# A change to a kernel

A Trainium2 kernel in raw Bass for eight cores. Each change is traced through the code before it is run; then its result is given, and at the end why.

## The inputs

The reference program's inputs, by name, type and shape, before any split over the cores:

~~~text
L0_attn_x: float32 [1, 8192, 2048]
L0_attn_Wq: float32 [2048, 2048]
L0_attn_Wk: float32 [512, 2048]
L0_attn_Wv: float32 [512, 2048]
L0_attn_Wo: float32 [2048, 2048]
L0_ffn_W_router: float32 [2048, 8]
L0_ffn_W_gate: float32 [2048, 5504]
L0_ffn_W_up: float32 [2048, 5504]
L0_ffn_W_down: float32 [5504, 2048]
L0_ffn_sA_gate: float32 [2048, 8]
L0_ffn_sB_gate: float32 [8, 5504]
L0_ffn_sA_up: float32 [2048, 8]
L0_ffn_sB_up: float32 [8, 5504]
L0_ffn_sA_down: float32 [5504, 8]
L0_ffn_sB_down: float32 [8, 2048]
L0_ffn_A_gate: float32 [8, 2048, 8]
L0_ffn_B_gate: float32 [8, 8, 5504]
L0_ffn_A_up: float32 [8, 2048, 8]
L0_ffn_B_up: float32 [8, 8, 5504]
L0_ffn_A_down: float32 [8, 5504, 8]
L0_ffn_B_down: float32 [8, 8, 2048]
L0_ffn_expert_bias: float32 [8]
~~~

## The kernel

This version passes the check below. Parts that the changes do not touch are left out, as marked.

~~~python
import numpy as np
import ml_dtypes
from contextlib import ExitStack
import concourse.bass as bass
import concourse.mybir as mybir
from concourse.bass_utils import run_bass_kernel_spmd
F32 = mybir.dt.float32
F16 = mybir.dt.float16
BF16 = mybir.dt.bfloat16
AF = mybir.ActivationFunctionType
ALU = mybir.AluOpType
AX = mybir.AxisListType
BF = ml_dtypes.bfloat16
D = 2048
NT = 8192
NCORE = 8
TPC = NT // NCORE
NMY = TPC // 128
NH = 16
NKV = 4
HD = 128
DFF = 5504
NDFF = DFF // 128
NCB = D // 128
NBLK = NT // 512
NKJ = NKV * NBLK
QG = [(0, 0), (0, 1), (1, 0), (3, 0), (2, 0)]
NQJ = 4 * len(QG)
NJ = NKJ + NQJ
NU = 2 * NH
GS = [3] * 10 + [2] + [3] * 10 + [2]
G0 = [sum(GS[:g]) for g in range(len(GS))]
NG = len(GS)
NTOT = NU * NG
NP = 6
NCH = 11
AJ = ([(w, 4 * b + t) for w in "kv" for b in range(2) for t in range(4)]
      + [(w, 4 * b + t) for b in range(2, NBLK) for w in "kv" for t in range(4)]
      + [("q", NKJ + q) for q in range(NQJ)])
AN = {job: n for n, job in enumerate(AJ)}
HJ = [(p, t) for p in range(2, 8) for t in range(4)]
HU = list(range(8)) + list(range(9, 25))
HG = {g: 2 if g == 10 else 1 for g in range(3, 18)}
HG0 = {g: 2 if g in (8, 10, 12) else 1 for g in range(5, 18)}
RMS_EPS = float(np.finfo(np.float32).eps)
LN_EPS = 1e-5
SCALE = HD ** -0.5
SHIFT = -5.0
CONST = 8320
KC = 10368
KSQ = KC + 4096
MBE = KSQ + 2048
SVB = MBE + 8192
VTMP = SVB + 2048
QST = VTMP + 2048
VNST = QST + 2048
XS = VNST + 1024
XT = XS + 8192
WK = XT + 6 * 4096
WV = WK + 16384
KTR = WV + 16384
VR = KTR + 65536
VNT = WV + 8192
ACCB = XS
YT3 = ACCB + 3 * 3072
PB = YT3 + 8192
C_SM = XS - 1024
X2A = ACCB
X20 = WK + 16384
C_TOK = X2A + 8192
X2B = PB
XN2B = PB + 8192
SGB = XN2B + 4096
HIDB = KTR
HIDC = VR
XN2T = KTR + 32768
RUP = VR + 32768
VBG = RUP + NCB * 152 * 2
VBU = VR + 49152
VBD = VBU + DFF * 2
WGU = [KC, X2A, KC + 8192]
WDP = [XN2B, XS - 1024 - 4096, YT3, YT3 + 4096, RUP, RUP + 4096, RUP + 8192, RUP + 12288, KC, KC + 8192, X2A]
X2R = [XN2T + NMY * 1536 * 2, X2B, VBU]
GU = [(0, 0), (1, 0), (2, 0), (0, 1), (1, 1), (2, 1)] + [(n, nh) for n in range(3, NDFF) for nh in range(2)]
NGU = len(GU)
class Tally:
    def __init__(self):
        self.n = 0
    def up(self):
        self.n += 1
        return 1
def build():
    nc = bass.Bass("TRN2", target_bir_lowering=False, dynamic_dma_scratch_size=8192)
    xT = nc.dram_tensor("xT", [NBLK, 128, NCB * 512], F32, kind="ExternalInput").ap()
    x_my = nc.dram_tensor("x_my", [TPC, D], F32, kind="ExternalInput").ap()
    wq_g = nc.dram_tensor("wq_g", [4, 128, 4 * D], F32, kind="ExternalInput").ap()
    wk_r = nc.dram_tensor("wk_r", [128, NCB * 512], F32, kind="ExternalInput").ap()
    wv_r = nc.dram_tensor("wv_r", [128, NCB * 512], F32, kind="ExternalInput").ap()
    woT = nc.dram_tensor("woT", [D, D], F32, kind="ExternalInput").ap()
    wg_r = nc.dram_tensor("wg_r", [NDFF, 128, D], F32, kind="ExternalInput").ap()
    wu_r = nc.dram_tensor("wu_r", [NDFF, 128, D], F32, kind="ExternalInput").ap()
    wd_r = nc.dram_tensor("wd_r", [4, 128, NDFF * 512], F32, kind="ExternalInput").ap()
    rup = nc.dram_tensor("rup", [128, NCB * 152], F32, kind="ExternalInput").ap()
    vbg = nc.dram_tensor("vbg", [72, DFF], F32, kind="ExternalInput").ap()
    vbu = nc.dram_tensor("vbu", [72, DFF], F32, kind="ExternalInput").ap()
    udn = nc.dram_tensor("udn", [128, NDFF * 72], F32, kind="ExternalInput").ap()
    vbd = nc.dram_tensor("vbd", [72, D], F32, kind="ExternalInput").ap()
    ebias = nc.dram_tensor("ebias", [128, 8], F32, kind="ExternalInput").ap()
    eye = nc.dram_tensor("eye", [128, 128], BF16, kind="ExternalInput").ap()
    out = nc.dram_tensor("out", [TPC, D], F32, kind="ExternalOutput").ap()
    qtd = nc.dram_tensor("qtd", [TPC, D], BF16, kind="Internal").ap()
    kd = nc.dram_tensor("kd", [NT, 512], BF16, kind="Internal").ap()
    x2d = nc.dram_tensor("x2d", [TPC, D], F32, kind="Internal").ap()
    ctx = ExitStack()
    def at(name, shape, dt, off):
        return nc.alloc_sbuf_tensor_at(name, shape, dt, offset=off)
    def ps(st, name, shape, dt):
        return st.enter_context(nc.psum_tensor(name, shape, dt))
    def sem(name):
        return ctx.enter_context(nc.semaphore(name))
    bump = [CONST]
    def small(name, shape, dt, size):
        t = at(name, shape, dt, bump[0])
        bump[0] += (size + 31) // 32 * 32
        assert bump[0] <= KC
        return t
# ... lines 127 to 143 left out
    ebias_sb = small("ebias_sb", [128, 8], F32, 32)
    kc = [at(f"kc{i}", [128, 512], F32, o) for i, o in enumerate([KC, KC + 2048, MBE])]
    ksq = [at(f"ksq{i}", [128, 512], BF16, KSQ + 1024 * i) for i in range(2)]
    khat = [at(f"khat{i}", [128, 512], BF16, MBE + 2048 + 1024 * i) for i in range(4)]
# ... lines 148 to 154 left out
    xsq = [at(f"xsq{i}", [128, 1024], BF16, KTR + 16384 + 4096 + 2048 * i) for i in range(2)]
    xt = [at(f"xt{i}", [128, 2048], BF16, o) for i, o in enumerate(
        [XT + 8192, XT + 12288, XT + 16384, XT + 20480, XT, XT + 4096, XS, XS + 4096])]
    wk_sb = at("wk_sb", [128, NCB * 512], BF16, WK)
    wv_sb = at("wv_sb", [128, NCB * 512], BF16, WV)
    wq_sb = [at(f"wq{i}", [128, 4 * D], BF16, o) for i, o in enumerate([KTR + 32768, KTR + 49152, WK, KTR + 16384])]
    vnT_sb = at("vnT_sb", [128, NKV * TPC], BF16, VNT)
    KT_sb = at("KT_sb", [128, NKV * NT], BF16, KTR)
# ... lines 163 to 168 left out
    P_sb = [at(f"P{i}", [128, 1536], BF16, PB + 3072 * i if i < 5 else QST) for i in range(NP)]
    yT = [at(f"yT{k}", [128, 4 * TPC], BF16, o) for k, o in enumerate([WK, WK + 8192, VR + 24576, YT3])]
    wo_sb = [at(f"wo{h}", [128, D], BF16, o + 4096 * (h % 4))
             for h, o in zip(range(NH), [KTR] * 4 + [VR] * 4 + [KTR + 16384] * 4 + [VR + 16384] * 2 + [XS - 8192] * 2)]
# ... lines 173 to 181 left out
    nmC = [at(f"nmC{i}", [128, 1], F32, C_SM + 352 + 32 * i) for i in range(2)]
    e8 = at("e8", [128, 8], F32, C_SM + 416)
    sc8 = at("sc8", [128, 8], F32, C_SM + 448)
    bi8 = at("bi8", [128, 8], F32, C_SM + 480)
# ... lines 186 to 199 left out
    hid = ([at(f"hid{n}", [128, TPC], BF16, WK + 2048 * n) for n in range(12)]
           + [at(f"hid{n}", [128, TPC], BF16, HIDB + 2048 * (n - 12)) for n in range(12, 28)]
           + [at(f"hid{n}", [128, TPC], BF16, HIDC + 2048 * (n - 28)) for n in range(28, NDFF)])
    wg_sb = [at(f"wg{i}", [128, D], BF16, o) for i, o in enumerate(WGU)]
    wu_sb = [at(f"wu{i}", [128, D], BF16, o + 4096) for i, o in enumerate(WGU)]
    udn_sb = at("udn_sb", [128, NDFF * 72], BF16, X2B)
    sg = [at(f"sg{i}", [128, 512], BF16, SGB + 1024 * i) for i in range(3)]
    wd_sb = [at(f"wdc{i}", [128, 2048], BF16, o) for i, o in enumerate(WDP)]
    ffn = at("ffn", [128, NMY * 1536], BF16, XN2T)
    x2r = [at(f"x2r{i}", [128, D], F32, o) for i, o in enumerate(X2R)]
    bnE = at("bnE", [128, NMY * 24], F32, C_SM)
    mvE = at("mvE", [128, 2], F32, C_SM + 768)
# ... lines 212 to 228 left out
    pC0 = ExitStack()
    T0f = ps(pC0, "T0f", [128, 512], F32)
    pC0.close()
    T0b = ps(pC, "T0b", [128, 1024], BF16)
# ... lines 233 to 278 left out
    vbd_in, udn_in = sem("vbd_in"), sem("udn_in")
    rt_done, e8_done, tok_done = sem("rt_done"), sem("e8_done"), sem("tok_done")
    wt_done, tw_done = sem("wt_done"), sem("tw_done")
    wg_in, wu_in = [sem(f"wg_in{i}") for i in range(3)], [sem(f"wu_in{i}") for i in range(3)]
# ... lines 283 to 292 left out
    def xt_at(b, cb):
        p = 4 * b + cb // 4
        return xt[p % 8][:, (cb % 4) * 512:(cb % 4 + 1) * 512]
    def v_tile(t):
        return V_sb[:, :].rearrange("p (k t d) -> p k t d", k=NKV, t=NT // 128)[:, :, t, :]
    def four(ap):
        return ap.rearrange("p (k d) -> p k d", k=4)
    def adds(n):
        u, g = divmod(n, NG)
        return u * (NG - 1) + (max(g - 1, 1) if g else 0)
    def two(ap):
        return ap.rearrange("p (k d) -> p k d", k=2)
    def half_block(b, hh):
        return two(xt[(4 * b + hh // 2) % 8][:, (hh % 2) * 1024:(hh % 2 + 1) * 1024])
    def pair(w, j, cb):
        return w[:, j * 4096 + cb * 256:j * 4096 + (cb + 1) * 256]
    def q_group(w, cb):
        return w[:, :].rearrange("p (k c d) -> p k c d", k=2, c=NCB)[:, :, cb, :]
    def x_own(i):
        b = i // 4 if i < NKJ else 14 + QG[(i - NKJ) // 4][1]
        return evb[b % 2][:, i % 4:i % 4 + 1]
    def tokens(t):
        return slice(t * 128, (t + 1) * 128)
    def sync(s):
        s.dma_start(out=eye_sb[:, :], in_=eye).then_inc(c_in, 16)
        s.dma_start(out=ebias_sb[:, :], in_=ebias).then_inc(c_in, 16)
        def store_k(i):
            s.wait_ge(kh_done, i + 1)
            s.dma_start(out=kd[i * 128:(i + 1) * 128, :], in_=khat[i % 4][:, :]).then_inc(k_st[i % 4], 16)
        def turn_k(h, r0, rows):
            s.dma_start_transpose(out=KT_sb[:, h * NT + r0:h * NT + r0 + rows].unsqueeze(1),
                                  in_=kd[r0:r0 + rows, h * 128:(h + 1) * 128]).then_inc(kt_in[h], 16)
        def turn_block(b):
            for j in range(4):
                s.wait_ge(k_st[j], 16 * (b + 1))
            turn_k(0, b * 512, 512)
        def store_group(q):
            grp, part = QG[q // 4]
            i = NKJ + q
            s.wait_ge(kh_done, i + 1)
            s.dma_start(out=qtd[part * 512 + (q % 4) * 128:part * 512 + (q % 4 + 1) * 128, grp * 512:(grp + 1) * 512],
                        in_=khat[i % 4][:, :]).then_inc(k_st[i % 4], 16)
        def load_q(u):
            h, part = divmod(u, 2)
            if (h // 4, part) in QG:
                for j in range(4):
                    s.wait_ge(k_st[j], 16 * (NBLK + QG.index((h // 4, part)) + 1))
            else:
                for i in range(2):
                    s.wait_ge(hq_st[i], 16 * 2 * (h // 2 - 1))
            s.dma_start_transpose(out=qth[u % 4][:, :].unsqueeze(1),
                                  in_=qtd[part * 512:(part + 1) * 512, h * 128:(h + 1) * 128]).then_inc(qth_in[u % 4], 16)
        def store_q(k):
            p, t = HJ[k]
            s.wait_ge(hh_done, k + 1)
            s.dma_start(out=qtd[512 + t * 128:640 + t * 128, p * 256:(p + 1) * 256], in_=qhb[k % 2][:, :]).then_inc(hq_st[k % 2], 16)
        for i in range(NKJ):
            store_k(i)
            if i % 4 == 1 and i >= 4:
                turn_block(i // 4 - 1)
        for q in range(NQJ):
# ... lines 354 to 379 left out
        for t in range(NMY):
            s.wait_ge(x2c_done, 4 * (t + 1))
            s.dma_start(out=x2d[tokens(t), :], in_=x2[t % 2][:, :]).then_inc(x2_st[t % 2], 16)
            if t + 2 < NMY:
                s.dma_start(out=xr[t % 2][:, :], in_=x_my[tokens(t + 2), :]).then_inc(xr_in[t % 2], 16)
        s.wait_ge(u_done, NGU)
        s.wait_ge(t2_done, NGU)
        for i in range(2):
            s.wait_ge(x2_st[i], 16 * (NMY // 2))
# ... lines 389 to 403 left out
    def gpsimd(g):
        g.memset(mhalf[:, :], -0.5)
        def xt_piece(p):
            b, k = divmod(p, 4)
            if p >= 8:
                if k < 3:
                    g.wait_ge(xt_free, 3 * (b - 2) + k + 1)
                else:
                    g.wait_ge(v_done, 4 * (b - 2) + 4)
            g.dma_start(out=xt[p % 8][:, :], in_=xT[b, :, k * 2048:(k + 1) * 2048]).then_inc(xt_in[p % 8], 16)
        def query_weights(grp, c):
            g.dma_start(out=wq_sb[grp][:, c * 2048:(c + 1) * 2048],
                        in_=wq_g[grp, :, c * 2048:(c + 1) * 2048]).then_inc(wq_in[grp], 16)
# ... lines 417 to 423 left out
        for p in range(8, 4 * NBLK):
            xt_piece(p)
            b = p // 4
            if p % 4 == 3 and 6 <= b < 14:
                query_weights((b - 6) // 4, (b - 6) % 4)
        g.wait_ge(sv_done, NBLK)
# ... lines 430 to 435 left out
        def then(ins):
            ins.then_inc(pool_seq, gp.up())
            g.wait_ge(pool_seq, gp.n)
        def hidden_hat(k):
# ... lines 440 to 451 left out
        def hidden_weights(p):
            if p >= 6:
                g.wait_ge(hj_done, 4 * (p - 3))
            for c in range(2):
                o = (p % 2) * 4096 + c * 2048
                g.dma_start(out=wqb[p % 2][:, c * 2048:(c + 1) * 2048], in_=wq_g[p // 2, :, o:o + 2048]).then_inc(hw_in[p % 2], 16)
        def out_weights(h):
            if h < 4 or h >= 14:
                g.wait_ge(hj_done, len(HJ))
            g.dma_start(out=wo_sb[h][:, :], in_=woT[tokens(h), :]).then_inc(wo_in[h // 4], 16)
# ... lines 462 to 480 left out
        for n in range(NDFF):
# ... lines 482 to 487 left out
            else:
                g.wait_ge(u_done, GU.index((n - 3, 1)) + 1)
            g.dma_start(out=wg_sb[n % 3][:, :], in_=wg_r[n]).then_inc(wg_in[n % 3], 16)
            g.dma_start(out=wu_sb[n % 3][:, :], in_=wu_r[n]).then_inc(wu_in[n % 3], 16)
# ... lines 492 to 495 left out
        for n in range(4 * NCH):
# ... lines 497 to 500 left out
            elif n == 4:
                g.wait_ge(u_done, NGU)
            elif n >= NCH:
                g.wait_ge(dch_done, n - NCH + 1)
            g.dma_start(out=wd_sb[n % NCH][:, 0:size], in_=wd_r[j, :, c * 2048:c * 2048 + size]).then_inc(wd_in[n % NCH], 16)
    def vector(v):
        dv = Tally()
        def step(ins):
            ins.then_inc(dve_seq, dv.up())
            v.wait_ge(dve_seq, dv.n)
        def x_add(b, hh):
            p = 4 * b + hh // 2
            v.wait_ge(xt_in[p % 8], 16 * (p // 8 + 1))
            s = two(sx[:, :])
            if hh == 1:
                if b >= 1:
                    v.wait_ge(sv_done, b)
                v.tensor_tensor(s, half_block(b, 0), half_block(b, 1), ALU.add).then_inc(sx_done, 1)
            else:
                v.wait_ge(sx_done, 8 * b + hh - 1)
                v.tensor_tensor(s, s, half_block(b, hh), ALU.add).then_inc(sx_done, 1)
        def q_add(b, hh):
            s = two(sq[:, :])
            v.wait_ge(xq_done, 8 * b + hh + 1)
            if hh == 1:
                v.tensor_tensor(s, two(xsq[0][:, :]), two(xsq[1][:, :]), ALU.add).then_inc(sq_sum, 1)
            else:
                v.wait_ge(sq_sum, 8 * b + hh - 1)
                v.tensor_tensor(s, s, two(xsq[hh % 2][:, :]), ALU.add).then_inc(sq_sum, 1)
        def fold(b):
            s = two(sx[:, :])
            v.wait_ge(sx_done, 8 * b + 7)
            v.tensor_tensor(s[:, 0, :], s[:, 0, :], s[:, 1, :], ALU.add).then_inc(sx_done, 1)
            s = two(sq[:, :])
            v.wait_ge(sq_sum, 8 * b + 7)
            v.tensor_tensor(s[:, 0, :], s[:, 0, :], s[:, 1, :], ALU.add).then_inc(sq_sum, 1)
        def stats(b):
            v.wait_ge(sv_done, b + 1)
            m = mv[b % 2]
            step(v.tensor_scalar(m[:, :], ssp[1][:, 0:8], 1.0 / D, None, ALU.mult))
            step(v.tensor_tensor(msq[:, :], m[:, 0:4], m[:, 0:4], ALU.mult))
            step(v.tensor_tensor(m[:, 4:8], m[:, 4:8], msq[:, :], ALU.subtract))
            v.tensor_scalar(evb[b % 2][:, :], m[:, 4:8], LN_EPS, RMS_EPS, ALU.add, ALU.mult).then_inc(var_done, 1)
        def neg_mean(b):
            v.wait_ge(rs_done, b + 1)
            v.scalar_tensor_tensor(nmr[b % 2][:, :], mv[b % 2][:, 0:4], -1.0, rr[b % 2][:, :],
                                   ALU.mult, ALU.mult).then_inc(nm_done, 1)
        def centre(i):
            b, c = divmod(i, 4)
            v.wait_ge(kq_done, i + 1)
            if i == 0:
                v.wait_ge(skn_done, 1)
            if c == 0:
                v.wait_ge(var_done, b + 1)
            if i >= 3:
                v.wait_ge(kh_done, i - 2)
            v.scalar_tensor_tensor(kc[i % 3][:, :], skn[:, :], mv[b % 2][:, c:c + 1], accp[AN["k", i] % 5][:, :],
                                   ALU.mult, ALU.add).then_inc(kc_done, 1)
        def reduce(i):
            v.wait_ge(sq_done, i + 1)
            if i >= 2:
                v.wait_ge(rk_done, i - 1)
            v.tensor_reduce(kss[i % 2][:, :], four(ksq[i % 2][:, :]), AX.X, ALU.add).then_inc(red_done, 1)
        def hat(i):
            v.wait_ge(rk_done, i + 1)
            if i >= 4:
                v.wait_ge(k_st[i % 4], 16 * (i // 4))
            src = kc[i % 3] if i < NKJ or i >= NJ - 3 else accp[AN["q", i] % 5]
            v.tensor_tensor(four(khat[i % 4][:, :]), four(src[:, :]), krk[i % 2][:, :].unsqueeze(2).to_broadcast([128, 4, 128]),
                            ALU.mult).then_inc(kh_done, 1)
        def own_centre(s, k):
            t = xt[(56 + 4 * s + k) % 8]
            if k == 0:
                v.wait_ge(mbh_done, s + 1)
                v.wait_ge(v_done, 4 * (15 + s))
            v.tensor_tensor(four(t[:, :]), four(t[:, :]), mbh[:, :].unsqueeze(1).to_broadcast([128, 4, 512]),
                            ALU.subtract).then_inc(xc_done, 1)
        def values_out(b, t):
            v.wait_ge(v_done, 4 * b + t + 1)
            v.wait_ge(vt_done, 4 * b + t + 1)
            v.scalar_tensor_tensor(v_tile(4 * b + t), four(accp[AN["v", 4 * b + t] % 5][:, :]), rr[b % 2][:, t:t + 1],
                                   four(vtmp[t % 2][:, :]), ALU.mult, ALU.add).then_inc(ve_done, 1)
        v.memset(onesb[:, :], 1.0)
        v.memset(onesh[:, :], 1.0).then_inc(ones_done, 1)
        def adds_of(b, h0, h1):
            for hh in range(h0, h1):
                x_add(b, hh)
                q_add(b, hh)
# ... lines 589 to 680 left out
        for q in range(NQJ):
# ... lines 682 to 685 left out
            if q >= 1:
                hat(i - 1)
            if q % 2 == 0 and 1 <= q // 2 <= NMY:
                t = q // 2 - 1
                v.wait_ge(vrs_done, t + 1)
                if t >= 1:
                    v.wait_ge(vtr_done, t)
                v.tensor_tensor(four(vnst[:, :]), v_tile(56 + t), vr4[:, :].unsqueeze(2).to_broadcast([128, 4, 128]),
                                ALU.mult).then_inc(vn_done, 1)
            if q % 2 == 1 and q // 2 < NMY:
                v.wait_ge(vsq_done, q // 2 + 1)
                step(v.tensor_reduce(vs4[:, :], four(vsq[:, :]), AX.X, ALU.add))
                v.tensor_scalar(vs4[:, :], vs4[:, :], 1e-24, None, ALU.max).then_inc(vred_done, 1)
            reduce(i)
            if q % 2 == 1 and 1 <= q // 2 <= NMY:
                t = q // 2 - 1
                v.wait_ge(vtr_done, t + 1)
# ... lines 703 to 718 left out
        def join(u, part):
            a = accs[u % 2]
            v.wait_ge(add_done, adds((u + 1) * NG))
            if part == 1:
                v.wait_ge(join_done, 2 * u + 1)
            v.tensor_tensor(a[:, 0:512], a[:, 0:512], a[:, (1 + part) * 512:(2 + part) * 512], ALU.add).then_inc(join_done, 1)
        def take_y(u):
            v.wait_ge(pv_done, (u + 1) * NG)
            v.tensor_copy(ysb[u % 2][:, :], yps[u % 2][:, :]).then_inc(ysb_done, 1)
        def vn_of(u):
            return vnT_sb[:, (u // 8) * TPC + (u % 2) * 512:(u // 8) * TPC + (u % 2 + 1) * 512]
        def product(u):
            v.wait_ge(ysb_done, u + 1)
            v.tensor_tensor(prod[:, :], ysb[u % 2][:, :], vn_of(u), ALU.mult).then_inc(prod_done, 1)
        def correct(u):
            v.wait_ge(dot_done, u + 1)
            if u == 0:
                for j in range(2):
                    v.wait_ge(k_st[j], 16 * (NJ // 4))
            v.tensor_tensor(corr[:, :], yps[u % 2][:, :], vn_of(u), ALU.mult).then_inc(corr_done, 1)
        def subtract(u):
            v.wait_ge(corr_done, u + 1)
            v.tensor_tensor(ysb[u % 2][:, :], ysb[u % 2][:, :], corr[:, :], ALU.subtract).then_inc(sub_done, 1)
        def take_sums(u):
            v.wait_ge(rsum_done, u + 1)
            v.tensor_copy(rsm[:, :], yps[u % 2][:, :]).then_inc(rsm_done, 1)
        def invert(u, part):
            r = rsm[:, part * 256:(part + 1) * 256]
            v.wait_ge(rsm_done, u + 1)
            v.reciprocal(r, r).then_inc(rec_done, 1)
        def divide(u):
            h, qb = divmod(u, 2)
            v.wait_ge(rec_done, 2 * u + 2)
            v.wait_ge(sub_done, u + 1)
            v.tensor_tensor(yT[h // 4][:, (h % 4) * TPC + qb * 512:(h % 4) * TPC + (qb + 1) * 512],
                            ysb[u % 2][:, :], rsm[:, :], ALU.mult).then_inc(yT_done, 1)
        def hidden_out(k):
            u = HU[k]
            v.wait_ge(hj_done, k + 1)
            if k >= 1:
                v.wait_ge(hh_done, k)
            v.tensor_copy(qraw[:, :], yps[(u + 1) % 2][:, 0:256]).then_inc(hr_done, 1)
        def hidden_reduce(k):
            v.wait_ge(hs_done, k + 1)
            v.tensor_reduce(hss[:, :], two(qsq[:, :]), AX.X, ALU.add).then_inc(hss_done, 1)
        for n in range(NTOT):
            u, g = divmod(n, NG)
            accumulate(n)
            if u >= 1:
# ... lines 768 to 775 left out
                if g == 20:
                    take_sums(u - 1)
            if g == 16 and u in HU:
                hidden_out(HU.index(u))
            if g == 19 and u in HU:
                hidden_reduce(HU.index(u))
            if u >= 2:
# ... lines 783 to 803 left out
        divide(NU - 1)
        def moments_wo(t):
            for c in range(4):
                v.wait_ge(wo_done, 2 * t + c // 2 + 1)
                ins = v.bn_stats(bnC[0][:, c * 6:(c + 1) * 6], wop[(2 * t + c // 2) % 3][:, (c % 2) * 512:(c % 2 + 1) * 512])
            step(ins)
            v.bn_aggr(mvC[0][:, :], bnC[0][:, :]).then_inc(cv_done, 1)
            v.wait_ge(cr_done, 2 * t + 1)
            v.scalar_tensor_tensor(nmC[0][:, :], mvC[0][:, 0:1], -1.0, rC[0][:, :], ALU.mult, ALU.mult).then_inc(cn_done, 1)
        def residual(t):
            v.wait_ge(xr_in[t % 2], 16 * (t // 2 + 1))
            for c in range(4):
                part = slice(c * 512, (c + 1) * 512)
                v.wait_ge(ce_done, 4 * t + c + 1)
                v.tensor_tensor(x2[t % 2][:, part], x2[t % 2][:, part], xr[t % 2][:, part], ALU.add).then_inc(x2c_done, 1)
            for c in range(4):
                v.wait_ge(x2c_done, 4 * t + c + 1)
                ins = v.bn_stats(bnC[1][:, c * 6:(c + 1) * 6], x2[t % 2][:, c * 512:(c + 1) * 512])
            step(ins)
            v.bn_aggr(mvC[1][:, :], bnC[1][:, :]).then_inc(cv_done, 1)
            v.wait_ge(cr_done, 2 * t + 2)
            v.scalar_tensor_tensor(nmC[1][:, :], mvC[1][:, 0:1], -1.0, rC[1][:, :], ALU.mult, ALU.mult).then_inc(cn_done, 1)
        def route(t):
            v.wait_ge(e8_done, t + 1)
            step(v.tensor_scalar(e8[:, :], e8[:, :], 1.0, None, ALU.add))
            step(v.reciprocal(sc8[:, :], e8[:, :]))
            step(v.tensor_tensor(bi8[:, :], sc8[:, :], ebias_sb[:, :], ALU.add))
            step(v.tensor_reduce(rst[:, 0:1], bi8[:, :], AX.X, ALU.max))
            step(v.tensor_scalar(mk8[:, :], bi8[:, :], rst[:, 0:1], None, ALU.is_equal))
            step(v.scalar_tensor_tensor(mk8[:, :], mk8[:, :], -1e30, bi8[:, :], ALU.mult, ALU.add))
            step(v.tensor_reduce(rst[:, 1:2], mk8[:, :], AX.X, ALU.max))
            step(v.tensor_scalar(mk8[:, :], bi8[:, :], rst[:, 1:2], None, ALU.is_ge))
            step(v.tensor_tensor(mk8[:, :], mk8[:, :], sc8[:, :], ALU.mult))
            step(v.tensor_reduce(rst[:, 2:3], mk8[:, :], AX.X, ALU.add))
            step(v.tensor_scalar(rst[:, 2:3], rst[:, 2:3], 1e-8, 8.0, ALU.add, ALU.mult))
            step(v.reciprocal(rst[:, 3:4], rst[:, 2:3]))
            step(v.tensor_scalar(w72f[:, 8:72].rearrange("p (e r) -> p e r", e=8),
                                 mk8[:, :].unsqueeze(2).to_broadcast([128, 8, 8]), rst[:, 3:4], None, ALU.mult))
            if t >= 1:
                v.wait_ge(wt_done, t)
            v.tensor_tensor(tok[:, 0:144].rearrange("p (c r) -> p c r", c=2),
                            T0f[:, 8:152].rearrange("p (c r) -> p c r", c=2),
                            w72f[:, :].unsqueeze(1).to_broadcast([128, 2, 72]), ALU.mult)
            v.tensor_copy(tok[:, 144:216], w72f[:, :]).then_inc(tok_done, 1)
        def place_factors(t):
            v.wait_ge(wt_done, t + 1)
            v.tensor_copy(tgu[:, :].rearrange("p (c q) -> p c q", c=3)[:, :, tokens(t)],
                          T1b[0:72, 0:384].rearrange("p (c q) -> p c q", c=3)).then_inc(tw_done, 1)
        step(v.memset(w72f[:, 0:8], 0.125))
        for s in range(NMY + 2):
            if 1 <= s <= NMY:
                moments_wo(s - 1)
                residual(s - 1)
            if s >= 2:
                route(s - 2)
                place_factors(s - 2)
        for i, (n, nh) in enumerate(GU):
            v.wait_ge(u_done, i + 1)
            v.wait_ge(silu_done, i + 1)
            if n == 8 and nh == 0:
                v.wait_ge(x2_st[0], 16 * (NMY // 2))
            v.tensor_tensor(hid[n][:, nh * 512:(nh + 1) * 512], sg[i % 3][:, :], gup[(i + 1) % 3][:, 512:1024],
                            ALU.mult).then_inc(hid_done, 1)
        for nh in range(2):
            v.wait_ge(t2_done, NGU - 1 + nh)
            part = slice(nh * 512, (nh + 1) * 512)
            v.tensor_tensor(t2s[:, part], t2p[0:72, part], tgu[:, 2 * TPC + nh * 512:2 * TPC + (nh + 1) * 512],
                            ALU.mult).then_inc(t2s_done, 1)
        for j in range(3):
            for q in range(NMY):
                v.wait_ge(q_done, j * NMY + q + 1)
                v.bn_stats(bnE[:, q * 24 + j * 6:q * 24 + (j + 1) * 6], ops[q][:, :]).then_inc(eb_done, 1)
        for t in range(NMY):
            v.wait_ge(q_done, 3 * NMY + t + 1)
            v.bn_stats(bnE[:, t * 24 + 18:t * 24 + 24], ops[t][:, :]).then_inc(eb_done, 1)
            v.wait_ge(eb_done, 3 * NMY + t + 1)
            v.bn_aggr(mvE[:, :], bnE[:, t * 24:(t + 1) * 24]).then_inc(eva_done, 1)
            v.wait_ge(er_done, t + 1)
            v.scalar_tensor_tensor(nmE[:, :], mvE[:, 0:1], -1.0, rE[:, :], ALU.mult, ALU.mult).then_inc(en_done, 1)
            x = x2r[t % 3]
            if t == NMY - 1:
                for c in range(4):
                    part = slice(c * 512, (c + 1) * 512)
                    v.wait_ge(xm_done, t + 1 + c)
                    v.tensor_tensor(x[:, part], x[:, part], x2r[2][:, part], ALU.add).then_inc(out_done, 1)
# ... lines 889 to 893 left out
    def scalar(a):
        ac = Tally()
        def rsqrt(dst, tmp, src, eps):
            a.activation(tmp, src, AF.Ln, bias=eps).then_inc(act_seq, ac.up())
            a.wait_ge(act_seq, ac.n)
            return a.activation(dst, tmp, AF.Exp, scale=-0.5)
        def x_square(b, hh):
            p = 4 * b + hh // 2
            a.wait_ge(xt_in[p % 8], 16 * (p // 8 + 1))
            if hh >= 2:
                a.wait_ge(sq_sum, 8 * b + max(hh - 2, 1))
            elif b >= 1:
                a.wait_ge(sq_sum, 8 * b)
            a.activation(two(xsq[hh % 2][:, :]), half_block(b, hh), AF.Square).then_inc(xq_done, 1)
        def x_rstd(b):
            a.wait_ge(var_done, b + 1)
            rsqrt(rr[b % 2][:, :], lnv[:, :], mv[b % 2][:, 4:8], LN_EPS).then_inc(rs_done, 1)
        def own_mean(s):
            a.wait_ge(sm_done, s + 1)
            if s == 1:
                a.wait_ge(xc_done, 4)
            a.activation(mbh[:, :], misc[:, :], AF.Copy, scale=1.0 / D).then_inc(mbh_done, 1)
        def square(i):
            if i < NKJ:
# ... lines 918 to 930 left out
        def k_rstd(i):
            a.wait_ge(red_done, i + 1)
            if i >= 2:
                a.wait_ge(kh_done, i - 1)
            a.activation(krk[i % 2][:, :], kss[i % 2][:, :], AF.Ln, bias=x_own(i), scale=1.0 / HD).then_inc(act_seq, ac.up())
            a.wait_ge(act_seq, ac.n)
            a.activation(krk[i % 2][:, :], krk[i % 2][:, :], AF.Exp, scale=-0.5).then_inc(rk_done, 1)
        def v_mean(b, t):
            n = 4 * b + t
            if t == 0:
                a.wait_ge(nm_done, b + 1)
            if n >= 2:
                a.wait_ge(ve_done, n - 1)
            a.activation(vtmp[t % 2][:, :], svb[:, :], AF.Copy, scale=nmr[b % 2][:, t:t + 1]).then_inc(vt_done, 1)
        for hh in range(8):
            x_square(0, hh)
        a.wait_ge(sk_done, 1)
        a.activation(skn[:, :], ssp[0][:, :], AF.Copy, scale=-1.0).then_inc(skn_done, 1)
        x_rstd(0)
        square(0)
# ... lines 951 to 1016 left out
        for q in range(NQJ):
# ... lines 1018 to 1020 left out
            t = q // 2
            if t < NMY and q % 2 == 0:
                if t == 0:
                    a.wait_ge(ve_done, 4 * NBLK)
                else:
                    a.wait_ge(vred_done, t)
                a.activation(four(vsq[:, :]), v_tile(56 + t), AF.Square).then_inc(vsq_done, 1)
            if t < NMY and q % 2 == 1:
                a.wait_ge(vred_done, t + 1)
                if t >= 1:
                    a.wait_ge(vn_done, t)
                rsqrt(vr4[:, :], lnv[:, :], vs4[:, :], 0.0).then_inc(vrs_done, 1)
        for n in range(NTOT):
            w = GS[n % NG] * 512
            a.wait_ge(s_done, n + 1)
            if n >= NP:
                a.wait_ge(pv_done, n - NP + 1)
                a.wait_ge(add_done, adds(n - NP + 1))
            a.activation(P_sb[n % NP][:, 0:w], S_ps[(n + 1) % 2][:, 0:w], AF.Exp, scale=SCALE, bias=SHIFT).then_inc(e_done, 1)
            if n == 1:
                k_rstd(NJ - 1)
        def chain(t):
            a.wait_ge(cv_done, 2 * t + 1)
            rsqrt(rC[0][:, :], lnC[:, :], mvC[0][:, 1:2], LN_EPS).then_inc(cr_done, 1)
            a.wait_ge(cn_done, 2 * t + 1)
            if t >= 2:
                a.wait_ge(x2_st[t % 2], 16 * (t // 2))
            for c in range(4):
                a.activation(x2[t % 2][:, c * 512:(c + 1) * 512],
                             wop[(2 * t + c // 2) % 3][:, (c % 2) * 512:(c % 2 + 1) * 512],
                             AF.Identity, scale=rC[0][:, :], bias=nmC[0][:, :]).then_inc(ce_done, 1)
        def normal(t):
            a.wait_ge(cv_done, 2 * t + 2)
            rsqrt(rC[1][:, :], lnC[:, :], mvC[1][:, 1:2], LN_EPS).then_inc(cr_done, 1)
            a.wait_ge(cn_done, 2 * t + 2)
            if t >= 2:
                a.wait_ge(tr_done, 2 * (t - 1))
            a.activation(xn2[t % 2][:, :], x2[t % 2][:, :], AF.Identity, scale=rC[1][:, :],
                         bias=nmC[1][:, :]).then_inc(xn2_done, 1)
        def place_xT(t):
            for r, T in enumerate((T0b, T1b)):
                a.wait_ge(tr_done, 2 * t + r + 1)
                a.activation(xn2T[:, :].rearrange("p (c q) -> p c q", c=NCB)[:, r * 8:(r + 1) * 8, tokens(t)],
                             T[:, :].rearrange("p (c q) -> p c q", c=8), AF.Copy).then_inc(xnT_done, 1)
        for s in range(NMY + 2):
            if s >= 2:
                place_xT(s - 2)
            if 1 <= s <= NMY:
                chain(s - 1)
            if s >= 2:
                a.wait_ge(rt_done, s - 1)
                if s >= 3:
                    a.wait_ge(tok_done, s - 2)
                a.activation(e8[:, :], T0f[:, 0:8], AF.Exp, scale=-1.0).then_inc(e8_done, 1)
            if 1 <= s <= NMY:
                normal(s - 1)
        for i in range(NGU):
            a.wait_ge(g_done, i + 1)
            if i >= 3:
                a.wait_ge(hid_done, i - 2)
            a.activation(sg[i % 3][:, :], gup[(i + 1) % 3][:, 0:512], AF.Silu).then_inc(silu_done, 1)
        for j in range(3):
            for q in range(NMY):
                a.wait_ge(eb_done, j * NMY + q + 1)
                a.activation(ffn[:, q * 1536 + j * 512:q * 1536 + (j + 1) * 512], ops[q][:, :], AF.Copy).then_inc(ev_done, 1)
        for t in range(NMY):
            a.wait_ge(eva_done, t + 1)
            if t >= 1:
                a.wait_ge(out_done, t)
            rsqrt(rE[:, :], lnE[:, :], mvE[:, 1:2], LN_EPS).then_inc(er_done, 1)
            a.wait_ge(en_done, t + 1)
            a.wait_ge(x2r_in[t % 3], 16 * (t // 3 + 1))
            if t == NMY - 1:
                a.wait_ge(out_st[2], 32)
                for c in range(4):
                    src = ffn[:, t * 1536 + c * 512:t * 1536 + (c + 1) * 512] if c < 3 else ops[t][:, :]
                    a.activation(x2r[2][:, c * 512:(c + 1) * 512], src, AF.Identity, scale=rE[:, :],
                                 bias=nmE[:, :]).then_inc(xm_done, 1)
                break
            a.activation(x2r[t % 3][:, :], x2r[t % 3][:, :], AF.Identity, bias=nmE[:, :]).then_inc(xm_done, 1)
    def tensor(te):
        def acc_free(n):
            if n < 5:
                return
            what, i = AJ[n - 5]
            if what == "k":
                te.wait_ge(kc_done, i + 1)
            elif what == "v":
                te.wait_ge(ve_done, i + 1)
            else:
                te.wait_ge(kh_done, i + 1)
        def xt_wait(b, k):
            p = 4 * b + k
            te.wait_ge(xt_in[p % 8], 16 * (p // 8 + 1))
        def key_product(b, t, cb):
            n = AN["k", 4 * b + t]
            mm = te.matmul(accp[n % 5][:, :], xt_at(b, cb)[:, tokens(t)], wk_sb[:, cb * 512:(cb + 1) * 512],
                           start=(cb == 0), stop=(cb == NCB - 1))
            if cb == NCB - 1:
                mm.then_inc(kq_done, 1)
# ... lines 1121 to 1135 left out
        def value_block(b):
            for cb in range(NCB):
                if b == 0 and cb % 4 == 0:
                    te.wait_ge(wv_in[cb // 4], 16)
                for t in range(4):
# ... lines 1141 to 1145 left out
                    if cb == NCB - 1:
                        mm.then_inc(v_done, 1)
                if cb % 4 == 3 and cb < NCB - 1:
                    mm.then_inc(xt_free, 1)
                if b == 0:
# ... lines 1151 to 1176 left out
        for b in range(2, NBLK):
            for t in range(4):
                acc_free(AN["k", 4 * b + t])
                for cb in range(NCB):
                    if t == 0 and cb % 4 == 0:
                        xt_wait(b, cb // 4)
                    key_product(b, t, cb)
                    if t == 0 and cb == 11:
                        x_sums(b)
            value_block(b)
        for q in range(NQJ):
# ... lines 1188 to 1197 left out
            for cb in range(NCB):
                mm = te.matmul(accp[n % 5][:, :], xt_at(14 + part, cb)[:, tokens(q % 4)], q_group(wq_sb[grp], cb),
                               start=(cb == 0), stop=(cb == NCB - 1))
                if cb == 3 and q % 2 == 0 and 2 <= q // 2 < NMY + 2:
                    t = q // 2 - 2
                    te.wait_ge(vn_done, t + 1)
# ... lines 1204 to 1211 left out
        def scores(n):
# ... lines 1213 to 1220 left out
            else:
                te.wait_ge(e_done, n - 1)
            if g == 0 and u % 8 == 0:
                te.wait_ge(kt_in[kvh], 16 * (4 if kvh else NBLK))
            if g == 0:
# ... lines 1226 to 1232 left out
        def values(n):
            u, g = divmod(n, NG)
            kvh = u // 8
            te.wait_ge(e_done, n + 1)
            if g == 0 and u == 1:
                te.wait_ge(hr_done, 1)
            if g == 0 and u >= 2:
                te.wait_ge(rsm_done, u - 1)
            for j in range(GS[g]):
# ... lines 1242 to 1245 left out
        def dots(u):
            te.wait_ge(prod_done, u + 1)
            if u + 1 in HU:
                te.wait_ge(hr_done, HU.index(u + 1) + 1)
            te.matmul(yps[u % 2][:, :], onesb[:, :], prod[:, :], start=True, stop=True).then_inc(dot_done, 1)
        def row_sums(u):
            te.wait_ge(corr_done, u + 1)
            te.wait_ge(join_done, 2 * u + 2)
            te.matmul(yps[u % 2][:, :], onesh[:, :], accs[u % 2][:, 0:512], start=True, stop=True).then_inc(rsum_done, 1)
        def hidden_part(u, c0, c1):
            k = HU.index(u)
            p, t = HJ[k]
            if c0 == 0:
                if u >= 1:
                    te.wait_ge(ysb_done, u)
                if t == 0 and p >= 4:
                    te.wait_ge(hw_in[p % 2], 32 * (p // 2 - 1))
            for cb in range(c0, c1):
# ... lines 1264 to 1268 left out
        for n in range(NTOT + 2):
# ... lines 1270 to 1277 left out
            parts = HG if u >= 1 else HG0
            if u in HU and g in parts:
                c = sum(parts[i] for i in parts if i < g)
                hidden_part(u, c, c + parts[g])
            if n >= 2:
                values(n - 2)
        def wo_part(t, half, h0, h1):
            if h0 == 0:
                n = 2 * t + half
                if n >= 3:
                    te.wait_ge(ce_done, 2 * (n - 2))
            for h in range(h0, h1):
                if t == 0 and half == 0:
                    if h % 4 == 0:
                        te.wait_ge(wo_in[h // 4], 64)
                    if h == NH - 1:
                        te.wait_ge(yT_done, NU - 1)
                for c in range(2):
                    mm = te.matmul(wop[(2 * t + half) % 3][:, c * 512:(c + 1) * 512],
                                   yT[h // 4][:, (h % 4) * TPC + t * 128:(h % 4) * TPC + (t + 1) * 128],
                                   wo_sb[h][:, half * 1024 + c * 512:half * 1024 + (c + 1) * 512],
                                   start=(h == 0), stop=(h == NH - 1))
            if h1 == NH:
                mm.then_inc(wo_done, 1)
        def turn(t):
            te.wait_ge(xn2_done, t + 1)
            for r, T in enumerate((T0b, T1b)):
                if t >= 1:
                    te.wait_ge(tok_done if r == 0 else tw_done, t)
                for j in range(8):
                    c = r * 8 + j
                    mm = te.transpose(T[:, j * 128:(j + 1) * 128], xn2[t % 2][:, c * 128:(c + 1) * 128], eye_sb[:, :])
                mm.then_inc(tr_done, 1)
        def router(t):
            te.wait_ge(xnT_done, 2 * t + 2)
            if t == 0:
                te.wait_ge(rup_in, 16)
            for cb in range(NCB):
                mm = te.matmul(T0f[:, 0:152], xn2T[:, cb * TPC + t * 128:cb * TPC + (t + 1) * 128],
                               rup_sb[:, cb * 152:(cb + 1) * 152], start=(cb == 0), stop=(cb == NCB - 1))
            mm.then_inc(rt_done, 1)
        def turn_factors(t):
            te.wait_ge(tok_done, t + 1)
            for k in range(3):
                mm = te.transpose(T1b[0:72, k * 128:(k + 1) * 128], tok[:, k * 72:(k + 1) * 72], eye_sb[:, :])
            mm.then_inc(wt_done, 1)
        te.wait_ge(yT_done, NU - 2)
        te.wait_ge(c_in, 32)
        for s in range(NMY):
            if s == NMY // 2:
                te.wait_ge(yT_done, NU)
            wo_part(s, 0, 0, 8)
            if s >= 2:
                router(s - 2)
            wo_part(s, 0, 8, NH)
            if s == 0:
                dots(NU - 1)
            wo_part(s, 1, 0, 8)
            if s == 0:
                row_sums(NU - 1)
            wo_part(s, 1, 8, NH)
            if s >= 2:
                turn_factors(s - 2)
            if s >= 1:
                turn(s - 1)
        def gate(i):
            n, nh = GU[i]
            te.wait_ge(wg_in[n % 3], 16 * (n // 3 + 1))
            if i == 0:
                te.wait_ge(xnT_done, NMY)
                te.wait_ge(ce_done, 28)
            elif i < 3:
                te.wait_ge(ce_done, 28 + 2 * i)
            else:
                te.wait_ge(hid_done, i - 2)
            if i == 3:
                te.wait_ge(xnT_done, 2 * NMY)
            for cb in range(NCB):
                te.matmul(gup[(i + 1) % 3][:, 0:512], wg_sb[n % 3][:, cb * 128:(cb + 1) * 128],
                          xn2T[:, cb * TPC + nh * 512:cb * TPC + (nh + 1) * 512], start=(cb == 0), stop=False)
            if i == 0:
                te.wait_ge(vbg_in, 16)
                te.wait_ge(tw_done, NMY // 2)
            if i == 3:
                te.wait_ge(tw_done, NMY)
            te.matmul(gup[(i + 1) % 3][:, 0:512], vbg_sb[:, n * 128:(n + 1) * 128], tgu[:, nh * 512:(nh + 1) * 512],
                      start=False, stop=True).then_inc(g_done, 1)
        def up(i):
            n, nh = GU[i]
            te.wait_ge(wu_in[n % 3], 16 * (n // 3 + 1))
            for cb in range(NCB):
                te.matmul(gup[(i + 1) % 3][:, 512:1024], wu_sb[n % 3][:, cb * 128:(cb + 1) * 128],
                          xn2T[:, cb * TPC + nh * 512:cb * TPC + (nh + 1) * 512], start=(cb == 0), stop=False)
            if i == 0:
                te.wait_ge(vbu_in, 16)
            te.matmul(gup[(i + 1) % 3][:, 512:1024], vbu_sb[:, n * 128:(n + 1) * 128],
                      tgu[:, TPC + nh * 512:TPC + (nh + 1) * 512], start=False, stop=True).then_inc(u_done, 1)
        def low_rank(i):
            n, nh = GU[i]
            te.wait_ge(hid_done, i + 1)
            if i == 0:
                te.wait_ge(udn_in, 16)
            te.matmul(t2p[0:72, nh * 512:(nh + 1) * 512], udn_sb[:, n * 72:(n + 1) * 72],
                      hid[n][:, nh * 512:(nh + 1) * 512], start=(n == 0), stop=(n == NDFF - 1)).then_inc(t2_done, 1)
        for i in range(NGU):
            if i == 2:
                router(NMY - 1)
            gate(i)
            if i == 0:
                router(NMY - 2)
            if i == 1:
                turn_factors(NMY - 2)
                turn(NMY - 1)
            if i >= 5:
                low_rank(i - 1)
            up(i)
            if i == 2:
                turn_factors(NMY - 1)
            if i == 4:
                for k in range(4):
                    low_rank(k)
        def down(j, q, f0, f1):
            for f in range(f0, f1):
                c = f // 4
                mm = te.matmul(ops[q][:, :], hid[f][:, tokens(q)], wd_sb[c][:, (f % 4) * 512:(f % 4 + 1) * 512],
                               start=(f == 0), stop=False)
            return mm
        def close(j, q):
            if j == 0 and q == 0:
                te.wait_ge(t2s_done, 2)
                te.wait_ge(vbd_in, 16)
            te.matmul(ops[q][:, :], t2s[:, tokens(q)], vbd_sb[:, j * 512:(j + 1) * 512],
                      start=False, stop=True).then_inc(q_done, 1)
        for j in range(3):
            for c in range(NCH):
                te.wait_ge(wd_in[c], 16 * (j + 1))
                f0, f1 = 4 * c, min(4 * c + 4, NDFF)
                if c == 0 or c == NCH - 1:
                    for q in range(NMY):
                        if c == 0 and j == 0:
                            if q in (0, 2):
                                te.wait_ge(hid_done, NGU - 2 + q // 2)
                            if q == 4:
                                low_rank(NGU - 1)
                            if q >= 6:
                                te.wait_ge(t2s_done, q - 5)
# ... lines 1424 to 1490 left out
def kernel(**inputs):
    in_maps = prep_inputs(inputs)
    nc = build()
    res = run_bass_kernel_spmd(nc, in_maps, core_ids=list(range(NCORE)))
    out = np.concatenate([np.asarray(r["out"]) for r in res.results], axis=0)
    return out.reshape(1, NT, D).astype(np.float32)
~~~

## The check

Each version is built for the chip and then run in the instruction-level simulator with its race detector on. The run must end, and the outputs must be finite and agree with the reference within bounds. A version can fail by a data race, a semaphore race, a deadlock, NaN or inf, wrong values, a read of memory that it has not written, or a refusal by the build. The simulator fills memory that was never written with NaN and refuses most reads of bytes that still belong to an earlier tile.

## Change 1, to the kernel above

~~~diff
--- before.py
+++ after.py
@@ -850,20 +850,29 @@
             v.tensor_copy(tgu[:, :].rearrange("p (c q) -> p c q", c=3)[:, :, tokens(t)],
                           T1b[0:72, 0:384].rearrange("p (c q) -> p c q", c=3)).then_inc(tw_done, 1)
         step(v.memset(w72f[:, 0:8], 0.125))
-        for s in range(NMY + 2):
-            if 1 <= s <= NMY:
-                moments_wo(s - 1)
-                residual(s - 1)
+        for s in range(1, NMY + 1):
+            moments_wo(s - 1)
+            if s >= 3:
+                place_factors(s - 3)
+            residual(s - 1)
             if s >= 2:
                 route(s - 2)
-                place_factors(s - 2)
-        for i, (n, nh) in enumerate(GU):
+        def hidden(i):
+            n, nh = GU[i]
             v.wait_ge(u_done, i + 1)
             v.wait_ge(silu_done, i + 1)
             if n == 8 and nh == 0:
                 v.wait_ge(x2_st[0], 16 * (NMY // 2))
             v.tensor_tensor(hid[n][:, nh * 512:(nh + 1) * 512], sg[i % 3][:, :], gup[(i + 1) % 3][:, 512:1024],
                             ALU.mult).then_inc(hid_done, 1)
+        hidden(0)
+        place_factors(NMY - 2)
+        hidden(1)
+        route(NMY - 1)
+        hidden(2)
+        place_factors(NMY - 1)
+        for i in range(3, NGU):
+            hidden(i)
         for nh in range(2):
             v.wait_ge(t2_done, NGU - 1 + nh)
             part = slice(nh * 512, (nh + 1) * 512)
@@ -1062,23 +1071,30 @@
                 a.wait_ge(tr_done, 2 * t + r + 1)
                 a.activation(xn2T[:, :].rearrange("p (c q) -> p c q", c=NCB)[:, r * 8:(r + 1) * 8, tokens(t)],
                              T[:, :].rearrange("p (c q) -> p c q", c=8), AF.Copy).then_inc(xnT_done, 1)
-        for s in range(NMY + 2):
-            if s >= 2:
-                place_xT(s - 2)
-            if 1 <= s <= NMY:
-                chain(s - 1)
-            if s >= 2:
-                a.wait_ge(rt_done, s - 1)
-                if s >= 3:
-                    a.wait_ge(tok_done, s - 2)
-                a.activation(e8[:, :], T0f[:, 0:8], AF.Exp, scale=-1.0).then_inc(e8_done, 1)
-            if 1 <= s <= NMY:
-                normal(s - 1)
-        for i in range(NGU):
+        def score(t):
+            a.wait_ge(rt_done, t + 1)
+            if t >= 1:
+                a.wait_ge(tok_done, t)
+            a.activation(e8[:, :], T0f[:, 0:8], AF.Exp, scale=-1.0).then_inc(e8_done, 1)
+        def gate_out(i):
             a.wait_ge(g_done, i + 1)
             if i >= 3:
                 a.wait_ge(hid_done, i - 2)
             a.activation(sg[i % 3][:, :], gup[(i + 1) % 3][:, 0:512], AF.Silu).then_inc(silu_done, 1)
+        for s in range(1, NMY + 1):
+            chain(s - 1)
+            if s >= 2:
+                place_xT(s - 2)
+            normal(s - 1)
+            if s >= 2:
+                score(s - 2)
+        gate_out(0)
+        gate_out(1)
+        place_xT(NMY - 1)
+        gate_out(2)
+        score(NMY - 1)
+        for i in range(3, NGU):
+            gate_out(i)
         for j in range(3):
             for q in range(NMY):
                 a.wait_ge(eb_done, j * NMY + q + 1)
@@ -1327,19 +1343,19 @@
             if s == NMY // 2:
                 te.wait_ge(yT_done, NU)
             wo_part(s, 0, 0, 8)
+            if s >= 3:
+                turn_factors(s - 3)
             if s >= 2:
-                router(s - 2)
+                turn(s - 2)
             wo_part(s, 0, 8, NH)
             if s == 0:
                 dots(NU - 1)
             wo_part(s, 1, 0, 8)
             if s == 0:
                 row_sums(NU - 1)
+            if s >= 2:
+                router(s - 2)
             wo_part(s, 1, 8, NH)
-            if s >= 2:
-                turn_factors(s - 2)
-            if s >= 1:
-                turn(s - 1)
         def gate(i):
             n, nh = GU[i]
             te.wait_ge(wg_in[n % 3], 16 * (n // 3 + 1))
@@ -1353,6 +1369,8 @@
             if i == 3:
                 te.wait_ge(xnT_done, 2 * NMY)
             for cb in range(NCB):
+                if i == 3 and cb == 11:
+                    turn_factors(NMY - 1)
                 te.matmul(gup[(i + 1) % 3][:, 0:512], wg_sb[n % 3][:, cb * 128:(cb + 1) * 128],
                           xn2T[:, cb * TPC + nh * 512:cb * TPC + (nh + 1) * 512], start=(cb == 0), stop=False)
             if i == 0:
@@ -1380,19 +1398,20 @@
             te.matmul(t2p[0:72, nh * 512:(nh + 1) * 512], udn_sb[:, n * 72:(n + 1) * 72],
                       hid[n][:, nh * 512:(nh + 1) * 512], start=(n == 0), stop=(n == NDFF - 1)).then_inc(t2_done, 1)
         for i in range(NGU):
+            gate(i)
+            if i == 0:
+                turn_factors(NMY - 3)
+                turn(NMY - 2)
             if i == 2:
                 router(NMY - 1)
-            gate(i)
+            if i >= 5:
+                low_rank(i - 1)
+            up(i)
             if i == 0:
                 router(NMY - 2)
             if i == 1:
                 turn_factors(NMY - 2)
                 turn(NMY - 1)
-            if i >= 5:
-                low_rank(i - 1)
-            up(i)
-            if i == 2:
-                turn_factors(NMY - 1)
             if i == 4:
                 for k in range(4):
                     low_rank(k)
~~~

### Trace

1. The hunks in order.
- Vector, C loop: becomes `range(1, NMY + 1)`. Order is moments_wo(s-1), place_factors(s-3), residual(s-1), route(s-2). The tail is hidden(0), place_factors(6), hidden(1), route(7), hidden(2), place_factors(7), hidden(3..). Touches T1b, T0f, tgu, tok, w72f, hid, tw_done, tok_done, hid_done.
- Scalar: order is chain(s-1), place_xT(s-2), normal(s-1), score(s-2). The tail is gate_out(0), gate_out(1), place_xT(7), gate_out(2), score(7), gate_out(3..). Touches e8, xn2, xn2T, sg, xnT_done, e8_done, silu_done.
- Tensor C loop: turn_factors(s-3) and turn(s-2) come after the first quarter, router(s-2) before the last.
- gate: turn_factors(7) inside gate(3) at cb 11.
- gate/up loop: gate(0), turn_factors(5), turn(6), up(0), router(6); gate(1), up(1), turn_factors(6), turn(7); gate(2), router(7), up(2).

2. Is every t still issued once, in an order the T banks tolerate? The Tensor loop gives turn 0..5, router 0..5, turn_factors 0..4. The gate part gives tf(5), turn(6), router(6), tf(6), turn(7), router(7), tf(7). Vector places 0..5 in the loop, then 6 and 7; it routes 0..6, then 7. Scalar places 0..6, then 7; it scores 0..6, then 7. The sequence per tile, turn(t), router(t), tf(t), turn(t+1), is the old one. Counts close at 16, 8 and 8.

3. T0 bank (T0f was released before T0b was allocated, so sharing is the case to test). turn(t) writes T0b after `tok_done >= t`, so route(t-1) has read T0f, and the Exp before it finished through e8_done. router(t) writes T0f after `te.wait_ge(xnT_done, 2 * t + 2)`, so place_xT(t) has read both T banks. Scalar reads before Vector through e8_done, so the two readers do not meet in the bank.

4. T1 bank. turn(t) with r=1 waits `tw_done >= t`, which is place_factors(t-1). tf(t) waits `tok_done, t + 1`; that follows rt_done t+1, hence router(t), hence xnT_done 2t+2. So Scalar's T1b read is finished. place_factors(t) waits wt_done t+1. The collision the PSUM page of the Trainium skill describes, two engines in one bank and quadrant, has no opening here.

5. Does a steady trip deadlock? Take s=4.
- Tensor: wo_part(4,0) needs ce_done 12, from chain(2). tf(1) needs tok_done 2, from route(1) in Vector s=3. turn(2) needs xn2_done 3, from normal(2) in Scalar s=3, plus tok_done 2 and tw_done 2.
- Vector s=4: moments_wo(3) needs wo_done 8, which Tensor s=3 finished, and Scalar's chain(3). place_factors(1) then needs wt_done 2, from tf(1) above, and supplies tw_done 2.
- Scalar s=4: place_xT(2) needs tr_done 6, from that turn(2). normal(3) needs tr_done 4. score(2) needs router(2), which needs xnT_done 6.

Each wait points to something already issued or independently reachable. At s=2, turn(0) needs only xn2_done 1 and its r=1 half has no wait; place_factors(-1) is excluded by `if s >= 3`.

6. The tail, Tensor i=0. gate(0) needs xnT_done 8 (tiles 0..3), ce_done 28 (chain(6)) and tw_done 4 (place 3, Vector s=6). None depends on gate(0). tf(5) needs tok_done 6: route(5), score(5), router(5), all loop trips s=7. turn(6) needs xn2_done 7 and tw_done 6; place_factors(5) in Vector s=8 gets wt_done 6 from tf(5), after moments_wo(7) with wo_done 16 already reached. router(6) needs xnT_done 14: place_xT(6) in Scalar s=8, after chain(7). Then score(6) and route(6) close Vector s=8.

7. i=1 to 3. hidden(0) needs u_done 1 and silu_done 1; gate_out(0) follows score(6). place(6) needs tf(6), after up(1), which needs only ce_done 30 and weights. turn(7) needs xn2_done 8, tok_done 7, tw_done 7; place(6) gives the last, and residual(7) and normal(7) come before it. gate(2) needs ce_done 32. router(7) needs xnT_done 16: place_xT(7) sits after gate_out(1), with g_done 2 and tr_done 16 met. score(7) sits after gate_out(2), g_done 3, reached before router(7). route(7) follows hidden(1), u_done 2.

gate(3) needs hid_done 1 and xnT_done 16; tf(7) needs tok_done 8. Then `te.wait_ge(tw_done, NMY)` needs place_factors(7), behind hidden(2), which needs u_done 3 from up(2), earlier on Tensor. The chain is acyclic.

8. Does tf(7) inside the open group of gate(3) damage it? gate(3) accumulates in gup[1][:, 0:512]; tf(7) writes T1b. A `first_mm` or transpose clears only its own bank. The six banks of gup lie beside those of T0 and T1, so T1b is in another bank and the partial sum stays.

9. Could low_rank start on a T bank that is still being read, if t2p takes those two banks? low_rank(0) comes after up(4), and Tensor has already passed tw_done 8 in gate(3). place_factors(7) follows route(7) on Vector, and score(7) precedes that. Both banks are quiet.

10. SBUF reuse. e8: score(t) waits tok_done t. tok: route(t) waits wt_done t. w72f: its rewrite follows e8_done t+1, which follows tok_done t, so the removed place_factors neighbour leaves no hole. lnC: the Ln of chain(s) follows cv_done 2s+1, given by Vector after `cr_done` of normal(s-1). xn2: normal(7) waits tr_done 12. xn2T and tgu: gate and up 0..2 read columns 0..511, while late tiles write 768 and up. hid0..hid2 lie at WK..WK+6144 over yT[0], whose readers ended with wo_done 16 before gate(0).

11. gup against wop reads. Slots for i=0,1,2 are 1,2,0, last held by n=13,14,15; ce_done 28, 30, 32 cover them, and moments_wo precedes those activations. These waits are unchanged.

12. turn(6) and turn(7) now read xn2 later: after gate(0), and after up(1) instead of before it. wd_sb[0] is at XN2B and wd_sb[1] at XS - 5120, and their load waits lie in left-out gpsimd lines, as does the udn load into X2B. Which events those loads await is not shown, so this stays open without counting as a fault.

13. Names: `hidden`, `score` and `gate_out` are local and defined before use, and turn_factors is defined before gate. No new operand form appears.

14. Weighing: no printed line gives a race, a cycle or a wrong value. The riskiest access is tf(7) inside gate(3), closed by tok_done 8 before it and tw_done 8 after it. What remains is the unseen weight-load waits. The forecast is a pass.

Verdict before the run: it passes the check (chance of passing: 85 in 100).

### Result

The version passed the check. It also gave the right result on a Trainium2 chip.

## Why change 1 passed

A near version deadlocked:

~~~text
DeadlockException: Deadlock detected!
simulate(): machine quiescent with 5 timeline(s) still parked — deadlock:
  Core 0: PE waits for DVE, DVE waits for PE.
  Core 0: PE is stuck at I-21727 (EventSemaphore, just before kernel.py:1360): hid_done (Sem223) is 0 and must be >= 1. DVE I-6666 (TensorTensor, kernel.py:867) would add 1, but comes 4 instructions after I-6662, where DVE is stuck; 85 more instructions would add to it.
  Core 0: DVE is stuck at I-6662 (EventSemaphore, just before kernel.py:850): wt_done (Sem212) is 7 and must be >= 8. PE I-21743 (Matmult, kernel.py:1324) would add 1, but comes 16 instructions after I-21727, where PE is stuck.
[cut]
~~~

From that version to this one (the hunks that bear on the fault; one other is left out):

~~~diff
--- before.py
+++ after.py
@@ -851,14 +851,13 @@
                           T1b[0:72, 0:384].rearrange("p (c q) -> p c q", c=3)).then_inc(tw_done, 1)
         step(v.memset(w72f[:, 0:8], 0.125))
-        for s in range(NMY + 3):
-            if 1 <= s <= NMY:
-                moments_wo(s - 1)
+        for s in range(1, NMY + 1):
+            moments_wo(s - 1)
             if s >= 3:
                 place_factors(s - 3)
-            if 1 <= s <= NMY:
-                residual(s - 1)
-            if 2 <= s < NMY + 2:
+            residual(s - 1)
+            if s >= 2:
                 route(s - 2)
-        for i, (n, nh) in enumerate(GU):
+        def hidden(i):
+            n, nh = GU[i]
             v.wait_ge(u_done, i + 1)
             v.wait_ge(silu_done, i + 1)
@@ -867,4 +866,12 @@
             v.tensor_tensor(hid[n][:, nh * 512:(nh + 1) * 512], sg[i % 3][:, :], gup[(i + 1) % 3][:, 512:1024],
                             ALU.mult).then_inc(hid_done, 1)
+        hidden(0)
+        place_factors(NMY - 2)
+        hidden(1)
+        route(NMY - 1)
+        hidden(2)
+        place_factors(NMY - 1)
+        for i in range(3, NGU):
+            hidden(i)
         for nh in range(2):
             v.wait_ge(t2_done, NGU - 1 + nh)
~~~

The tightest place is `gate(3)`. It first waits `te.wait_ge(hid_done, i - 2)`, that is `hid_done` 1, and only then, at `cb == 11`, issues `turn_factors(NMY - 1)`, which brings `wt_done` to 8. So Vector must finish `hidden(0)` before it waits for that count. The new tail does this: `hidden(0)`, `place_factors(NMY - 2)`, `hidden(1)`, `route(NMY - 1)`, `hidden(2)`, then `place_factors(NMY - 1)`.

In the near version Vector's loop ran to `range(NMY + 3)`, so `place_factors(7)` came before every `hidden`. The message says exactly this: DVE I-6662 waits for `wt_done` 8 and stands at 7. The add is PE I-21743, 16 instructions after I-21727, where PE waits for `hid_done` 1; the first add to that is I-6666, 4 after I-6662. The message names the whole cycle, and the printed difference touches only Vector; the one hunk that is left out is not shown.

Scalar's order matters too. `gate_out(0)` now precedes `place_xT(NMY - 1)` and `score(NMY - 1)`. With the new Vector order and the old Scalar order, `hidden(0)` would need a Silu behind `place_xT(7)`, hence `turn(7)`, `tw_done` 7 and `place_factors(6)`, which follows `hidden(0)` (not run). The deciding rule, that each engine stops in program order at an unmet wait, is seen in the message.

The trace in hindsight. The forecast was right. Step 7 decided it: it follows `gate(3)`, `tok_done` 8, `place_factors(7)` behind `hidden(2)` and `up(2)`, and finds the chain acyclic, which is the place where the near version stopped.

Step 10 is false in "late tiles write 768 and up": `turn_factors(5)` is issued after `gate(0)`, so `place_factors(5)` writes `tgu` columns 640 to 767 late as well. These still lie above the 0 to 511 that the first three gates read, so its conclusion stands.

Step 12 rested on left-out `gpsimd` waits for the loads over `xn2` and left them open; the pass settles that in the simulator, and the right result on the chip agrees.

To carry over. When work of a finished phase is interleaved into the next phase's loop on one engine, list each other engine's waits in program order around it: here a wait on `wt_done` had to come after the `hid_done` increment that the producer of that count waits for first.
